# A change to a kernel

A Trainium2 kernel in raw Bass. Each change is traced through the code before it is run; then its result is given, and at the end why.

## The reference

~~~python
import numpy as np
import jax
import jax.numpy as jnp
def _softmax(x, axis=-1):
    return jax.nn.softmax(x, axis=axis)
def _gelu(x):
    return jax.nn.gelu(x, approximate=True)
def _silu(x):
    return jax.nn.silu(x)
def _sigmoid(x):
    return jax.nn.sigmoid(x)
def _layernorm(x, axis=-1, eps=1e-05):
    m = jnp.mean(x, axis=axis, keepdims=True)
    v = jnp.var(x, axis=axis, keepdims=True)
    return (x - m) / jnp.sqrt(v + eps)
def _scatter_add(tgt, idx, src, axis=0):
    return tgt.at[idx].add(src)
def _segment_sum(src, seg, n):
    return jax.ops.segment_sum(src, seg, n)
kernel_name = 'mk_adj_resnorm_d2_adj_r2_0a8c50'
def setup_inputs(seed: int=0):
    np.random.seed(seed)
    _w = jnp.asarray
    def _rec_inputs():
        import jax
        import jax.numpy as jnp
        _gk = jax.random.key(seed)
        x = -0.0003482 + 1 * jax.random.normal(jax.random.fold_in(_gk, 1), (8, 1024, 512), jnp.float32)
        _a = jax.random.bernoulli(jax.random.fold_in(_gk, 2), 0.00390625, (8, 1024, 1024))
        _a = jnp.logical_or(_a, jnp.swapaxes(_a, -1, -2))
        _a = jnp.logical_or(_a, jnp.eye(1024, dtype=bool))
        _af = _a.astype(jnp.float32)
        _af = _af * jax.random.uniform(jax.random.fold_in(_gk, 3), (8, 1024, 1024), jnp.float32, 0.05, 0.999837)
        adj = _af
        return (x, adj)
    x, adj = _rec_inputs()
    def _L0_gnn_setup():
        import jax, jax.numpy as jnp
        import numpy as np
        B, K, D = (256, 36, 512)
        N_KERNELS = 4
        OUT_DIM = 512
        OUT_PER_KERNEL = OUT_DIM // N_KERNELS
        key = jax.random.key(seed)
        k1, k2, k3, k4, k5 = jax.random.split(key, 5)
        neighbourhood_features = jax.random.normal(k1, (B, K, D), dtype=jnp.float32)
        region_relation_weights = jax.random.uniform(k2, (B, K, K), dtype=jnp.float32)
        mean_relation = jax.random.uniform(k3, (N_KERNELS,), dtype=jnp.float32)
        precision_relation = jax.random.uniform(k4, (N_KERNELS,), dtype=jnp.float32)
        bound = 1.0 / np.sqrt(D)
        W = jax.random.uniform(k5, (N_KERNELS, OUT_PER_KERNEL, D), dtype=jnp.float32, minval=-bound, maxval=bound)
        return {'neighbourhood_features': neighbourhood_features, 'region_relation_weights': region_relation_weights, 'mean_relation': mean_relation, 'precision_relation': precision_relation, 'W': W}
    _L0_gnn_all = _L0_gnn_setup()
    _L0_gnn_in = {k: v for k, v in _L0_gnn_all.items() if k in ('mean_relation', 'precision_relation', 'W')}
    del _L0_gnn_all
    def _L1_gnn_setup():
        import jax, jax.numpy as jnp
        import numpy as np
        B, N, H, E = (64, 256, 512, 4)
        BN_EPS = 1e-05
        key = jax.random.key(seed)
        ks = jax.random.split(key, 6)
        x = jax.random.normal(ks[0], (B, N, H), dtype=jnp.float32)
        adj = jax.random.uniform(ks[1], (B, N, N), dtype=jnp.float32)
        stdv = 1.0 / np.sqrt(H)
        expert_w = jax.random.uniform(ks[2], (E, H, H), minval=-stdv, maxval=stdv, dtype=jnp.float32)
        r_std = 1.0 / np.sqrt(H)
        router_w = jax.random.uniform(ks[3], (H, E), minval=-r_std, maxval=r_std, dtype=jnp.float32)
        router_b = jax.random.uniform(ks[4], (E,), minval=-r_std, maxval=r_std, dtype=jnp.float32)
        bn_gamma = jnp.ones((E, H), dtype=jnp.float32)
        bn_beta = jnp.zeros((E, H), dtype=jnp.float32)
        return {'x': x, 'adj': adj, 'router_w': router_w, 'router_b': router_b, 'expert_w': expert_w, 'bn_gamma': bn_gamma, 'bn_beta': bn_beta}
    _L1_gnn_all = _L1_gnn_setup()
    _L1_gnn_in = {k: v for k, v in _L1_gnn_all.items() if k in ('router_w', 'router_b', 'expert_w', 'bn_gamma', 'bn_beta')}
    del _L1_gnn_all
    return {'x': x, 'adj': adj, 'L0_gnn_mean_relation': _L0_gnn_in['mean_relation'], 'L0_gnn_precision_relation': _L0_gnn_in['precision_relation'], 'L0_gnn_W': _L0_gnn_in['W'], 'L1_gnn_router_w': _L1_gnn_in['router_w'], 'L1_gnn_router_b': _L1_gnn_in['router_b'], 'L1_gnn_expert_w': _L1_gnn_in['expert_w'], 'L1_gnn_bn_gamma': _L1_gnn_in['bn_gamma'], 'L1_gnn_bn_beta': _L1_gnn_in['bn_beta']}
def reference(x, adj, L0_gnn_mean_relation, L0_gnn_precision_relation, L0_gnn_W, L1_gnn_router_w, L1_gnn_router_b, L1_gnn_expert_w, L1_gnn_bn_gamma, L1_gnn_bn_beta):
    import jax
    import jax.numpy as jnp
    def _L0_gnn_ref(neighbourhood_features, region_relation_weights, mean_relation, precision_relation, W):
        import jax, jax.numpy as jnp
        import numpy as np
        B, K, D = (256, 36, 512)
        N_KERNELS = 4
        OUT_DIM = 512
        OUT_PER_KERNEL = OUT_DIM // N_KERNELS
        b, k, d = neighbourhood_features.shape
        diff = (region_relation_weights[..., None] - mean_relation) ** 2
        w = jnp.exp(-0.5 * diff / (1e-14 + precision_relation ** 2))
        w = w / jnp.sum(w, axis=-1, keepdims=True)
        ws = jnp.sum(w, axis=2)
        weighted = ws[..., None] * neighbourhood_features[:, :, None, :]
        out = jnp.einsum('bknd,nod->bkno', weighted, W)
        return out.reshape(b, k, -1)
    def _L1_gnn_ref(x, adj, router_w, router_b, expert_w, bn_gamma, bn_beta):
        import jax, jax.numpy as jnp
        import numpy as np
        B, N, H, E = (64, 256, 512, 4)
        BN_EPS = 1e-05
        scores = x.mean(axis=1) @ router_w + router_b
        top1 = jnp.argmax(scores, axis=-1)
        n_exp = expert_w.shape[0]
        W = expert_w[top1]
        support = jnp.einsum('bnh,bhk->bnk', x, W)
        out = jnp.einsum('bnm,bmk->bnk', adj, support)
        s = jax.ops.segment_sum(out.sum(axis=1), top1, num_segments=n_exp)
        ss = jax.ops.segment_sum((out * out).sum(axis=1), top1, num_segments=n_exp)
        cnt = jax.ops.segment_sum(jnp.ones_like(top1, dtype=out.dtype), top1, num_segments=n_exp) * out.shape[1]
        cnt = jnp.maximum(cnt, 1.0)[:, None]
        mean = s / cnt
        var = ss / cnt - mean * mean
        m = mean[top1][:, None, :]
        inv = jax.lax.rsqrt(var[top1][:, None, :] + BN_EPS)
        y = (out - m) * inv * bn_gamma[top1][:, None, :] + bn_beta[top1][:, None, :]
        return jax.nn.relu(y)
    x = _layernorm(x + _L0_gnn_ref(x, adj, L0_gnn_mean_relation, L0_gnn_precision_relation, L0_gnn_W), axis=-1)
    x = _layernorm(x + _L1_gnn_ref(x, adj, L1_gnn_router_w, L1_gnn_router_b, L1_gnn_expert_w, L1_gnn_bn_gamma, L1_gnn_bn_beta), axis=-1)
    return x
_drawn_inputs = setup_inputs
def setup_inputs(seed=0):
    import zlib
    import numpy as np
    out = dict(_drawn_inputs(seed))
    spreads = {'L1_gnn_bn_gamma': (1.0, 0.2), 'L1_gnn_bn_beta': (0.0, 0.1)}
    factors = {}
    for name, (base, spread) in spreads.items():
        noise = np.random.default_rng([zlib.crc32(name.encode()), seed]).standard_normal(out[name].shape)
        drawn = base * np.exp(spread * noise) if base else spread * noise
        out[name] = jnp.asarray(drawn.astype(out[name].dtype))
    for name, factor in factors.items():
        out[name] = (out[name] * factor).astype(out[name].dtype)
    return out
~~~

## The kernel

This version passes the check below. Parts that the changes do not touch are left out, as marked.

~~~python
from contextlib import ExitStack
import concourse.bass as bass
from concourse import mybir
ALU = mybir.AluOpType
ACT = mybir.ActivationFunctionType
F32 = mybir.dt.float32
F16 = mybir.dt.float16
I32 = mybir.dt.int32
AX_X = mybir.AxisListType.X
P = 128
LN_EPS = 1e-5
BN_EPS = 1e-5
SUM_SCALE = 2.0 ** 60
X_SCALE = 2.0 ** 4
# ... lines 15 to 20 stand in the diff
class Slot:
    def __init__(self, p, r, total, span=SPAN):
        self.p, self.r, self.total, self.span = p, r, total, span
        self.fixed = isinstance(p, int)
    def live(self, lag=0):
        return not self.fixed or 0 <= self.span * self.p + self.r - lag < self.total
    def mod(self, m, lag=0):
        return (self.r - lag) % m
    def div(self, m, lag=0):
        return self.p * (self.span // m) + (self.r - lag) // m
    def count(self, per=1, plus=0, lag=0):
        return self.p * (self.span * per) + (per * (self.r - lag) + plus)
def wait(eng, sem, value):
    if isinstance(value, int) and value <= 0:
        return
    eng.wait_ge(sem, value)
def held(eng, value):
    return value if isinstance(value, int) else eng.to_reg(value)
def gnn_program(nc, x, adj, mean_rel, prec_rel, w0, router_w, router_b, expert_w, gamma, beta, x1_spill,
                out_spill, out):
    NB, NR, D = x.shape
    NK = mean_rel.shape[0]
    E = expert_w.shape[0]
    T = NR // P
    C = D // P
    G = 4
    HALF = NR // 2
    TILES = NB * T
    KW = D // NK
    assert T == 8 and C == 4 and NK == 4 and HALF == 512 and KW == P and TILES % SPAN == 0
    with ExitStack() as ctx:
# ... lines 52 to 55 left out
        def sems(name, n):
            return [sem(f"{name}{i}") for i in range(n)]
        adj_in = sb("adj_in", [P, 2, NR])
        x_in = sb("x_in", [P, T, D])
        adjT = sb("adjT", [P, 2, 2, T, NR], F16)
        x1p = sb("x1p", [P, 2, 2, T, D], F16)
# ... lines 62 to 65 left out
        tot = sb("tot", [P, 2, NR])
        zT = sb("zT", [P, 2, C, HALF])
        o_stage = sb("o_stage", [P, 2, HALF])
        ident = sb("ident", [P, P])
        ones = sb("ones", [1, P])
# ... lines 71 to 77 left out
        y_stat = sb("y_stat", [P, 2, 6])
        y_mv = sb("y_mv", [P, 2, G, 2])
# ... lines 80 to 87 left out
        pad = sb("pad", [P, 1])
# ... lines 89 to 108 left out
        b_scale = sb("b_scale", [P, NB, C])
        b_bias = sb("b_bias", [P, NB, C])
        ps_adjT = ctx.enter_context(nc.psum_tensor("ps_adjT", [P, 2, 512], F32))
        ps_xT = ctx.enter_context(nc.psum_tensor("ps_xT", [P, 512], F32))
        ps_h = ctx.enter_context(nc.psum_tensor("ps_h", [P, 512], F32))
        ps_z = ctx.enter_context(nc.psum_tensor("ps_z", [P, 2, 512], F32))
        ps_o = ctx.enter_context(nc.psum_tensor("ps_o", [P, 512], F32))
        ps_s = ctx.enter_context(nc.psum_tensor("ps_s", [P, 512], F32))
        adj_landed = sems("adj_landed", 2)
        x_landed = sems("x_landed", T)
        w_landed = sem("w_landed")
        o_stored = sems("o_stored", 2)
        x1_stored = sems("x1_stored", 2)
# ... lines 122 to 124 left out
        pe_adjT, pe_xT, pe_h, pe_z, pe_o = (sem(f"pe_{k}") for k in ("adjT", "xT", "h", "z", "o"))
        pe_mean, pe_score, pe_w0, pe_hot, pe_back = (sem(f"pe_{k}") for k in ("mean", "score", "w0", "hot", "back"))
        act_sq, act_w, act_adjT, act_xT = (sem(f"act_{k}") for k in ("sq", "w", "adjT", "xT"))
        act_ln, act_rec, act_z, act_o = (sem(f"act_{k}") for k in ("ln", "rec", "z", "o"))
        act_lnv, act_rstd, act_bn, act_relu = (sem(f"act_{k}") for k in ("lnv", "rstd", "bn", "relu"))
        act_lnv2, act_rstd2, act_out = (sem(f"act_{k}") for k in ("lnv2", "rstd2", "out"))
        dve_tot, dve_ws, dve_y, dve_stat, dve_mv = (sem(f"dve_{k}") for k in ("tot", "ws", "y", "stat", "mv"))
        dve_x1, dve_ostat, dve_omv, dve_meanT = (sem(f"dve_{k}") for k in ("x1", "ostat", "omv", "meanT"))
        dve_routing, dve_oagg = sem("dve_routing"), sem("dve_oagg")
        dve_route, dve_const, dve_w0, dve_bn = (sem(f"dve_{k}") for k in ("route", "const", "w0", "bn"))
        dve_y2, dve_stat2, dve_mv2 = (sem(f"dve_{k}") for k in ("y2", "stat2", "mv2"))
# ... lines 136 to 153 stand in the diff
        def run_slots(eng, body):
            for r in range(SPAN):
                body(Slot(0, r, TILES))
            with eng.Fori(1, PAIRS) as p:
                for r in range(SPAN):
# ... lines 159 to 179 stand in the diff
        def _(sp):
            sp.dma_start(neg_mu[:], mean_rel.rearrange("(o k) -> o k", o=1).broadcast_to([P, NK])).then_inc(const_landed, 16)
            sp.dma_start(neg_alpha[:], prec_rel.rearrange("(o k) -> o k", o=1).broadcast_to([P, NK])).then_inc(const_landed, 16)
            def load_adj(s, ahead):
                squared = held(sp, s.count(4, plus=4 * (ahead - 1)))
                transposed = held(sp, s.count(2, plus=2 * (ahead - 1)))
                wait(sp, act_sq, squared)
                wait(sp, pe_adjT, transposed)
                k = s.mod(2, -ahead)
                src = adj.rearrange("b (t p) n -> (b t) p n", p=P)[s.count(1, plus=ahead)]
                sp.dma_start(adj_in[:, k, :], src).then_inc(adj_landed[k], 16)
            def load_x(s, ahead):
                if s.mod(G, T - ahead) == 0 and s.live(T - ahead):
                    split = held(sp, s.count(1, plus=G, lag=T - ahead))
                    stored = held(sp, s.div(T, T - ahead) * 16 + 16)
                    wait(sp, pool_x1, split)
                    wait(sp, x1_stored[s.mod(T, T - ahead) // G], stored)
                k = s.mod(T, -ahead)
                src = x.rearrange("b (t p) n -> (b t) p n", p=P)[s.count(1, plus=ahead)]
                sp.dma_start(x_in[:, k, :], src).then_inc(x_landed[k], 16)
            for k in range(2):
                sp.dma_start(adj_in[:, k, :], adj[0, k * P:(k + 1) * P, :]).then_inc(adj_landed[k], 16)
                sp.dma_start(x_in[:, k, :], x[0, k * P:(k + 1) * P, :]).then_inc(x_landed[k], 16)
                if k == 0:
                    sp.dma_start(wgt[:, 1, :, 0:D], w0.rearrange("n o d -> o n d")).then_inc(w0_landed, 16)
            sp.dma_start(rw[:], router_w.rearrange("(c p) e -> p c e", p=P)).then_inc(const_landed, 16)
            sp.dma_start(rb[:], router_b.rearrange("(o e) -> o e", o=1)).then_inc(const_landed, 16)
            def body(s):
                fetch = s.mod(T, C_LAG) == 0 and s.live(C_LAG)
                if fetch:
                    routed = held(sp, s.div(T, C_LAG) + 1)
                    used = held(sp, s.count(1, lag=C_LAG))
                    wait(sp, dve_route, routed)
                    wait(sp, pe_o, used)
                if s.live(-2):
                    load_x(s, 2)
                if fetch:
                    m = s.mod(2 * T, C_LAG) // T
                    e = sp.value_load(sc_int[0:1, m:m + 1], min_val=0, max_val=E - 1)
                    sp.dma_start(w_sel[:], expert_w.rearrange("e (c p) k -> e p c k", p=P)[e]).then_inc(w_landed, 16)
                if s.live(-2):
                    load_adj(s, 2)
            for r in range(SPAN):
                body(Slot(0, r, TILES))
            with sp.Fori(1, PAIRS - 1) as p:
                for r in range(SPAN):
                    body(Slot(p, r, TILES))
# ... lines 227 to 264 stand in the diff
            pool.wait_ge(pool_const, 1)
            nc.gpsimd.affine_select(out=ident[:], in_=ident[:], compare_op=ALU.not_equal, fill=1.0, base=0,
                                    pattern=[[-1, P]], channel_multiplier=1).then_inc(pool_const, 1)
# ... lines 268 to 272 left out
            def body(s):
                if s.mod(G) == 1 and s.live(G + 1):
                    pool.wait_ge(dve_x1, s.count(1, lag=1))
                    g = s.mod(SPAN, G + 1) // G
# ... lines 277 to 284 stand in the diff
                        pool.wait_ge(pool_hi, s.count(1, plus=t - h * G + 1, lag=G + 1))
                        nc.gpsimd.tensor_tensor(x1p[:, m, 1, t, :], x_in[:, t, :], x1p[:, m, 0, t, :],
                                                ALU.subtract).then_inc(pool_x1, 1)
                if s.live(C_LAG + 1) and not kept(s):
                    pool.wait_ge(act_o, s.count(1, plus=1, lag=C_LAG + 1))
                    k = s.mod(4, C_LAG + 1)
                    half = s.mod(T, C_LAG + 1) // 4
                    dst = out_spill.rearrange("b (c p) n -> b c p n", p=P)[
                        s.div(T, C_LAG + 1), k, :, half * HALF:(half + 1) * HALF]
                    pool.dma_start(dst, o_stage[:, k % 2, :]).then_inc(o_stored[k % 2], 16)
            run_slots(pool, body)
            def shifts(s):
                for g in range(2):
                    r = s.mod(2) * 2 + g
                    pool.wait_ge(act_rstd2, s.count(2, plus=g + 1))
                    wait(pool, act_out, s.count(T, plus=g * G, lag=2) + G)
# ... lines 301 to 307 stand in the diff
            act.wait_ge(dve_const, 2)
            def body(s):
                if s.live(C_LAG + 1):
# ... lines 311 to 321 stand in the diff
                    wait(act, dve_ws, s.count(NK, plus=-NK))
                    if s.fixed and s.p == 0 and s.r == 1:
                        act.wait_ge(pe_w0, C)
                    def square(k):
                        nc.scalar.activation(wgt[:, m, k, :], adj_in[:, a, :], ACT.Square,
                                             bias=neg_mu[:, k:k + 1]).then_inc(act_sq, 1)
                    def weigh(k):
                        act.wait_ge(act_sq, s.count(4, plus=k + 1))
# ... lines 330 to 335 stand in the diff
                    nc.scalar.activation(xT[:, m, 0, :, :].rearrange("p c n -> p (c n)"), ps_xT[:],
                                         ACT.Copy, scale=X_SCALE).then_inc(act_xT, 1)
                    weigh(0)
# ... lines 339 to 344 left out
                    if t % 4 == 0:
                        wait(act, pe_z, s.count(1, plus=-12))
                    for h in range(2):
                        act.wait_ge(pe_adjT, s.count(2, plus=h + 1))
                        nc.scalar.activation(adjT[:, b, 0, 4 * h:4 * h + 4, t * P:(t + 1) * P],
                                             ps_adjT[:, h, :].rearrange("p (c n) -> p c n", c=4),
                                             ACT.Copy, scale=ADJ_SCALE).then_inc(act_adjT, 1)
                if s.live(B_LAG):
                    u, half, k = s.mod(2, B_LAG), s.mod(T, B_LAG) // 4, s.mod(4, B_LAG)
                    act.wait_ge(pe_z, s.count(1, plus=1, lag=B_LAG))
                    if k == 0:
                        wait(act, pe_o, s.count(1, plus=-4, lag=B_LAG))
                    nc.scalar.activation(zT[:, half, k, :], ps_z[:, u, :], ACT.Copy,
                                         scale=1.0 / (ADJ_SCALE * X1_SCALE)).then_inc(act_z, 1)
                if s.mod(G) == 0 and s.live(G):
                    g = s.mod(2 * G, G) // G
                    act.wait_ge(dve_mv, s.count(1))
                    nc.scalar.activation(ln_var[:], y_mv[:, g, :, 1], ACT.Ln, bias=eps_x1[:, 0:1],
# ... lines 363 to 373 stand in the diff
            act.wait_ge(act_bn, 1)
            nc.scalar.activation(e_scale[:], e_lnv[:], ACT.Exp, scale=-0.5).then_inc(act_bn, 1)
# ... lines 376 to 392 stand in the diff
                    r = s.mod(2, lag) * 2 + g
                    act.wait_ge(dve_mv2, s.count(T, plus=(g + 1) * G, lag=lag))
                    nc.scalar.activation(r_var[:, r, :], r_mv[:, r, :, 1], ACT.Ln, bias=eps_out[:, 0:1]).then_inc(act_lnv2, 1)
                    act.wait_ge(act_lnv2, s.count(2, plus=g + 1, lag=lag))
# ... lines 397 to 403 stand in the diff
                        nc.scalar.activation(row, row, ACT.Identity, bias=r_nmr[:, r, t:t + 1],
                                             scale=r_std[:, r, t:t + 1]).then_inc(act_out, 1)
            def rows(s):
                relu(s, (0, 1))
                scales(s, 2, 1)
                relu(s, (2, 3))
                norm(s, 2, 1, range(0, 3))
# ... lines 411 to 421 stand in the diff
            v.memset(eps_out[:], LN_EPS * X1_SCALE ** 2)
            dve.wait_ge(const_landed, 64)
            v.tensor_tensor(neg_alpha[:], neg_alpha[:], neg_alpha[:], ALU.mult).then_inc(dve_w0, 1)
# ... lines 425 to 431 left out
            for c in range(C):
                dve.wait_ge(pe_w0, c + 1)
                v.tensor_scalar(w0T[:, 0, c, :], ps_adjT[:, c % 2, :], W0_SCALE, None, ALU.mult).then_inc(dve_w0, 1)
                dve.wait_ge(dve_w0, 2 * c + 3)
                v.scalar_tensor_tensor(out=w0T[:, 1, c, :], in0=ps_adjT[:, c % 2, :], scalar=W0_SCALE,
                                       in1=w0T[:, 0, c, :], op0=ALU.mult, op1=ALU.subtract).then_inc(dve_w0, 1)
            def body(s):
                m, j, t = s.mod(2), s.mod(2, 1), s.mod(T, 1)
                if s.live():
                    dve.wait_ge(act_w, s.count(4, plus=2))
                    v.tensor_tensor(tot[:, m, :], wgt[:, m, 0, :], wgt[:, m, 1, :], ALU.add).then_inc(dve_tot, 1)
                    dve.wait_ge(act_xT, s.count(1, plus=1))
# ... lines 444 to 465 stand in the diff
                        dve.wait_ge(act_adjT, s.count(2, plus=h + 1))
                        v.scalar_tensor_tensor(out=adjT[:, b, 1, 4 * h:4 * h + 4, t * P:(t + 1) * P],
# ... lines 468 to 480 stand in the diff
                        last.then_inc(dve_oagg, 1)
                        dve.wait_ge(dve_oagg, s.div(T, C_LAG + 1) + 1)
# ... lines 483 to 488 stand in the diff
                    dve.wait_ge(act_rstd, s.div(G))
                    for t in range(G):
                        row = x_in[:, h * G + t, :]
                        v.tensor_scalar(row, row, y_mv[:, g, t, 0:1], rstd[:, g, t:t + 1],
                                        ALU.subtract, ALU.mult).then_inc(dve_x1, 1)
                if s.mod(T) == 3 and s.live(T):
                    dve.wait_ge(pe_mean, s.div(T))
                    v.tensor_scalar(meanT[:], ps_s[:, 0:C], 1.0 / (NR * X1_SCALE), None, ALU.mult).then_inc(dve_meanT, 1)
                if s.live():
                    j, t = s.mod(2), s.mod(T)
                    dve.wait_ge(act_rec, s.count(1, plus=1))
                    for k in range(NK):
                        v.scalar_tensor_tensor(out=wgt[:, j, k, :], in0=wgt[:, j, k, :], scalar=SUM_SCALE / (X_SCALE * W0_SCALE),
                                                      in1=tot[:, j, :], op0=ALU.mult, op1=ALU.mult,
                                                      accum_out=wsum[:, j, k:k + 1]).then_inc(dve_ws, 1)
                    dve.wait_ge(pe_h, s.count(1, plus=1))
                    dve.wait_ge(x_landed[t], s.div(T) * 16 + 16)
                    for k in range(NK):
                        f = slice(k * KW, (k + 1) * KW)
                        dve.wait_ge(dve_ws, s.count(NK, plus=k + 1))
                        v_y = v.scalar_tensor_tensor(out=x_in[:, t, f], in0=ps_h[:, f], scalar=wsum[:, j, k:k + 1],
                                                     in1=x_in[:, t, f], op0=ALU.mult, op1=ALU.add)
# ... lines 511 to 539 left out
            for e in range(E):
                prod = bn_a[:, e * NB * C * 2:(e + 1) * NB * C * 2].rearrange("p (k b) -> p k b", b=NB)
                last = v.tensor_tensor(prod, o_mv[:].rearrange("p b c s -> p (c s) b"),
# ... lines 543 to 550 left out
            for e in range(E):
                last = v.tensor_scalar(e_sum[:, e, :], e_sum[:, e, :], e_cnt[:, e:e + 1], None, ALU.mult)
# ... lines 553 to 565 left out
            for e_val, b_val in ((e_scale, b_scale), (e_bias, b_bias)):
                for c in range(C):
                    last = v.tensor_tensor(bn_a[:, c * NB * E:(c + 1) * NB * E].rearrange("p (b e) -> p b e", b=NB),
                                           hot[:], e_val[:, :, c].rearrange("p (o e) -> p o e", o=1)
                                           .broadcast_to([P, NB, E]), ALU.mult)
                then(last)
                then(v.tensor_reduce(b_val[:].rearrange("p b c -> p c b"),
                                     bn_a[:, 0:C * NB * E].rearrange("p (c b e) -> p c b e", c=C, b=NB),
                                     AX_X, ALU.add))
            assert done[0] == BN_DONE
# ... lines 576 to 588 stand in the diff
                    if s.live(two):
                        dve.wait_ge(dve_stat2, s.count(T, plus=t - 1))
                        if (t - 2) % G == 0:
                            wait(dve, act_out, s.count(T, plus=t - 2 - 3 * G))
# ... lines 593 to 606 stand in the diff
            PARTS = ((0, 0), (0, 1), (1, 0))
            pe.wait_ge(pool_const, 2)
            pe.wait_ge(w0_landed, 16)
            for c in range(C):
                if c >= 2:
                    pe.wait_ge(dve_w0, 2 * c)
                for n in range(NK):
                    last = te.transpose(ps_adjT[:, c % 2, n * P:(n + 1) * P],
                                        wgt[:, 1, n, c * P:(c + 1) * P], ident[:])
                last.then_inc(pe_w0, 1)
            pe.wait_ge(dve_w0, 2 + 2 * C)
            pe.wait_ge(dve_const, 3)
            def body(s):
                if s.live():
                    a, m = s.mod(2), s.mod(2)
                    pe.wait_ge(adj_landed[a], s.div(2) * 16 + 16)
                    for h in range(2):
                        wait(pe, dve_adjT, s.count(2, plus=h - 1))
                        for c in range(4):
                            j = 4 * h + c
                            last = te.transpose(ps_adjT[:, h, c * P:(c + 1) * P], adj_in[:, a, j * P:(j + 1) * P], ident[:])
                        last.then_inc(pe_adjT, 1)
                    pe.wait_ge(x_landed[s.mod(T)], s.div(T) * 16 + 16)
                    wait(pe, dve_xT, s.count(1))
                    for c in range(C):
                        last = te.transpose(ps_xT[:, c * P:(c + 1) * P], x_in[:, s.mod(T), c * P:(c + 1) * P], ident[:])
                    last.then_inc(pe_xT, 1)
                if s.live(B_LAG):
                    b, half, k = s.mod(2 * T, B_LAG) // T, s.mod(T, B_LAG) // 4, s.mod(4, B_LAG)
                    if s.mod(T, B_LAG) == 0:
# ... lines 637 to 639 left out
                        for c in range(C):
                            for t in range(T):
                                for part in range(2):
                                    last = te.matmul(ps_s[:, c:c + 1], x1p[:, b, part, t, c * P:(c + 1) * P],
# ... lines 644 to 647 left out
                    for t in range(T):
                        for i, (left, right) in enumerate(PARTS):
                            last = te.matmul(ps_z[:, s.mod(2, B_LAG), :], x1p[:, b, left, t, k * P:(k + 1) * P],
# ... lines 651 to 653 left out
                if s.live(C_LAG):
                    half, k = s.mod(T, C_LAG) // 4, s.mod(4, C_LAG)
                    if s.mod(T, C_LAG) == 0:
                        pe.wait_ge(w_landed, s.div(T, C_LAG) * 16 + 16)
                    if k == 0:
                        pe.wait_ge(act_z, s.count(1, plus=4, lag=C_LAG))
                    wait(pe, act_o, s.count(1, lag=C_LAG))
                    for c in range(C):
                        last = te.matmul(ps_o[:], w_sel[:, c, k * P:(k + 1) * P], zT[:, half, c, :],
                                         start=(c == 0), stop=(c == C - 1))
                    last.then_inc(pe_o, 1)
                if s.live():
                    pe.wait_ge(dve_xT, s.count(1, plus=1))
                    wait(pe, dve_y, s.count(1))
                    for c in range(C):
                        for i, (left, right) in enumerate(PARTS):
                            last = te.matmul(ps_h[:], xT[:, s.mod(2), left, c, :], w0T[:, right, c, :],
                                             start=(c + i == 0), stop=(c == C - 1 and i == 2))
                    last.then_inc(pe_h, 1)
                if s.mod(T) == 3 and s.live(T):
                    pe.wait_ge(dve_meanT, s.div(T))
                    for c in range(C):
                        last = te.matmul(ps_s[0:1, 8:8 + E], meanT[:, c:c + 1], rw[:, c, :],
                                         start=(c == 0), stop=(c == C - 1))
                    last.then_inc(pe_score, 1)
            run_slots(pe, body)
            pe.wait_ge(dve_route, NB)
# ... lines 681 to 694 stand in the diff
    import numpy as _np
    import concourse.bacc as _bacc
    from concourse import mybir as _mybir
# ... lines 698 to 704 left out
    nb, rows, width = inputs['x'].shape
    x1_spill = nc.dram_tensor("x1_spill", (nb, rows, width), F32, kind="Internal").ap()
    out_spill = nc.dram_tensor("out_spill", (nb, width, rows), F32, kind="Internal").ap()
    out = nc.dram_tensor("out_0_dram", (nb, rows, width), F32, kind="ExternalOutput").ap()
    gnn_program(nc, *args, x1_spill, out_spill, out)
    r = _run(nc, [arrays], core_ids=[0])
    return r.results[0]["out_0_dram"]
~~~

## The check

Each version is built for the chip and then run in the instruction-level simulator with its race detector on. The run must end, and the outputs must be finite and agree with the reference within bounds. A version can fail by a data race, a semaphore race, a deadlock, NaN or inf, wrong values, a read of memory that it has not written, or a refusal by the build. The simulator fills memory that was never written with NaN and refuses most reads of bytes that still belong to an earlier tile. The race detector takes semaphore waits and drains, with what follows from them, as order. Queue order serves between TensorE's matmuls and transposes, except in the row-tile case below; on another engine it does not order a compute instruction's write after an earlier compute instruction's read, whatever the distance. It also counts as data races, when nothing orders them, two engines on one PSUM bank and 32-partition quadrant, reads included; two matmuls from different row tiles of one tiling mode into one bank and quadrant; and two Pool instructions in which different Q7 cores both read or both write the same 16 partitions, the cores being counted from each operand's start partition. A wait on an engine's compute instruction covers its earlier compute instructions. Most reads of SBUF or PSUM bytes last written under another tensor's name are refused, padding included.

## Change 1, to the kernel above

~~~diff
--- before.py
+++ after.py
@@ -15,6 +15,7 @@
 W0_SCALE = 2.0 ** 8
 ADJ_SCALE = 2.0 ** 10
 X1_SCALE = 2.0 ** 8
+RING = 5
 SPAN = 16
 B_LAG = 10
 C_LAG = 14
@@ -136,18 +137,19 @@
         pool_nmr = sem("pool_nmr")
         dve_xT, dve_adjT = sem("dve_xT"), sem("dve_adjT")
         pool_const, pool_hi, pool_x1 = sem("pool_const"), sem("pool_hi"), sem("pool_x1")
-        o_back, x1_back, y_stored = sems("o_back", 4), sems("x1_back", 4), sems("y_stored", 4)
+        o_back, x1_back, y_stored = (sems(name, RING) for name in ("o_back", "x1_back", "y_stored"))
         wgt_flat = wgt[:].rearrange("p a k n -> p (a k n)")
         adjT_flat = adjT[:].rearrange("p a h t n -> p (a h t n)").bitcast(F32)
         x1p_flat = x1p[:].rearrange("p a h t n -> p (a h t n)").bitcast(F32)
         bn_a = tot[:, 0, 0:2 * NB * C * E]
         BUF = T * D
-        areas = [wgt_flat[:, 0:BUF], x_in[:].rearrange("p t n -> p (t n)"),
-                 adjT_flat[:, 0:BUF], adjT_flat[:, BUF:2 * BUF],
-                 wgt_flat[:, BUF:2 * BUF], x1p_flat[:, 0:BUF],
-                 adjT_flat[:, 2 * BUF:3 * BUF], adjT_flat[:, 3 * BUF:4 * BUF]]
-        o_buf = [areas[2 * i].rearrange("p (c n) -> p c n", c=C) for i in range(4)]
-        y_buf = [areas[2 * i + 1].rearrange("p (t n) -> p t n", t=T) for i in range(4)]
+        areas = [(wgt_flat[:, BUF:2 * BUF], x_in[:].rearrange("p t n -> p (t n)")),
+                 (wgt_flat[:, 0:BUF], adjT_flat[:, 0:BUF]),
+                 (adjT_flat[:, BUF:2 * BUF], x1p_flat[:, 0:BUF]),
+                 (adjT_flat[:, 2 * BUF:3 * BUF], adjT_flat[:, 3 * BUF:4 * BUF]),
+                 (x1p_flat[:, BUF:2 * BUF], zT[:].rearrange("p h c n -> p (h c n)"))]
+        o_buf = [o.rearrange("p (c n) -> p c n", c=C) for o, _ in areas]
+        y_buf = [y.rearrange("p (t n) -> p t n", t=T) for _, y in areas]
         ps_y = [ps_adjT[:, 0, :], ps_adjT[:, 1, :], ps_xT[:], ps_h[:]]
         PAIRS = TILES // SPAN
         LAST = TILES + C_LAG + 1
@@ -159,21 +161,22 @@
                     body(Slot(p, r, TILES))
             for n in range(TILES, LAST):
                 body(Slot(PAIRS, n - TILES, TILES))
-        def run_steps(eng, body, last):
-            for i in range(4):
-                body(Slot(0, i, NB, 4))
-            with eng.Fori(1, NB // 4) as q:
-                for i in range(4):
-                    body(Slot(q, i, NB, 4))
-            for i in range(last):
-                body(Slot(NB // 4, i, NB, 4))
+        def run_steps(body, last):
+            for n in range(NB + last):
+                body(Slot(0, n, NB, NB))
         def batch_of(s, lag=0):
-            return NB - 1 if s.fixed and 4 * s.p + s.r == lag else s.count(1, plus=-1, lag=lag)
-        def kept(unit):
-            return unit.fixed and SPAN * unit.p + unit.r - (C_LAG + 1) >= TILES - T
+            n = s.r - lag
+            return NB - 1 - n if n < 2 else n - 2
+        def landed(sems_, s, lag=0):
+            return sems_[s.mod(RING, lag)], s.div(RING, lag) * 16 + (16 if s.mod(RING, lag) else 0)
+        def kept(s):
+            return s.fixed and s.p == PAIRS
         def out_unit(s):
             half, k = s.mod(T, C_LAG + 1) // 4, s.mod(4, C_LAG + 1)
-            return o_buf[0][:, k, half * HALF:(half + 1) * HALF] if kept(s) else o_stage[:, k % 2, :]
+            if kept(s):
+                pair = 0 if s.div(T, C_LAG + 1) == NB - 1 else 1
+                return o_buf[pair][:, k, half * HALF:(half + 1) * HALF]
+            return o_stage[:, k % 2, :]
         BN_VAR, BN_DONE = 10, 18
         block = ctx.enter_context(nc.Block())
         @block.sync
@@ -227,38 +230,40 @@
             for n in range(TILES - SPAN, LAST):
                 body(Slot(n // SPAN, n % SPAN, TILES))
             def last_pass(s):
-                if s.live():
-                    i, b = s.mod(4), batch_of(s)
-                    first = s.fixed and s.p == 0
-                    load = not (first and i == 0)
-                    if load:
-                        if first:
-                            sp.wait_ge(pe_z, TILES if i == 3 else TILES - T)
-                            if i == 2:
-                                sp.wait_ge(dve_ws, NK * TILES)
-                        else:
-                            sp.wait_ge(pe_back, s.count(T, lag=3))
-                            if i > 0:
-                                sp.wait_ge(o_back[i], s.div(4) * 16)
-                        for k in range(2):
-                            sp.wait_ge(o_stored[k], s.count(64))
-                            sp.wait_ge(x1_stored[k], s.count(16))
-                        sp.dma_start(o_buf[i], out_spill.rearrange("b (c p) n -> b p c n", p=P)[b]).then_inc(o_back[i], 16)
-                if s.live(4):
-                    j = s.mod(4)
+                n, b = s.r, batch_of(s)
+                i = s.mod(RING)
+                if n == 1:
+                    sp.wait_ge(o_stored[0], (TILES - 2 * T) * 8 + 16)
+                    sp.wait_ge(dve_ws, NK * (TILES - 1))
+                    sp.dma_start(o_buf[i][:, 0, 0:HALF], out_spill[b, 0:P, 0:HALF]).then_inc(o_back[i], 16)
+                elif 1 < n < NB:
+                    if n < RING:
+                        sp.wait_ge(pe_z, TILES - T if n == 2 else TILES)
+                    else:
+                        sp.wait_ge(pe_back, (n - RING + 1) * T)
+                        wait(sp, *landed(o_back, s, RING))
+                    for k in range(2):
+                        sp.wait_ge(o_stored[k], (b + 1) * T * 8)
+                    sp.dma_start(o_buf[i], out_spill.rearrange("b (c p) n -> b p c n", p=P)[b]).then_inc(o_back[i], 16)
+                if s.live(RING):
                     for g in range(2):
-                        sp.wait_ge(act_out, s.count(T, plus=(g + 1) * G, lag=4))
-                        dst = out.rearrange("b (g t p) n -> b g p t n", g=2, p=P)[batch_of(s, 4), g]
-                        sp.dma_start(dst, y_buf[j][:, g * G:(g + 1) * G, :]).then_inc(y_stored[j], 16)
-                if s.live() and load:
-                    if not first:
-                        sp.wait_ge(y_stored[i], s.div(4) * 32)
-                        if i > 0:
-                            sp.wait_ge(x1_back[i], s.div(4) * 16)
+                        sp.wait_ge(act_out, s.count(T, plus=(g + 1) * G, lag=RING))
+                        dst = out.rearrange("b (g t p) n -> b g p t n", g=2, p=P)[batch_of(s, RING), g]
+                        sp.dma_start(dst, y_buf[i][:, g * G:(g + 1) * G, :]).then_inc(y_stored[i], 16)
+                if 0 < n < NB:
+                    if n >= RING:
+                        sp.wait_ge(y_stored[i], 32)
+                        wait(sp, *landed(x1_back, s, RING))
+                    elif n == 4:
+                        sp.wait_ge(pe_o, TILES)
+                    elif n == 1:
+                        sp.wait_ge(pe_z, TILES - T)
+                    for k in range(2):
+                        sp.wait_ge(x1_stored[k], (b + 1) * 16)
                     sp.dma_start(y_buf[i], x1_spill.rearrange("b (t p) n -> b p t n", p=P)[b]).then_inc(x1_back[i], 16)
-            run_steps(sp, last_pass, 4)
-            for i in range(4):
-                sp.wait_ge(y_stored[i], NB // 4 * 32)
+            run_steps(last_pass, RING)
+            for i in range(RING):
+                sp.wait_ge(y_stored[i], len(range(i, NB, RING)) * 32)
         @block.gpsimd
         def _(pool):
             nc.gpsimd.memset(ident[:], 0.0).then_inc(pool_const, 1)
@@ -277,8 +282,9 @@
                     h, m = g % 2, g // 2
                     if h == 0:
                         wait(pool, pe_z, s.count(1, plus=-T, lag=G + 1))
-                    dst = x1_spill.rearrange("b (g t p) n -> (b g) p t n", g=2, p=P)[s.div(G, G + 1)]
-                    pool.dma_start(dst, x_in[:, h * G:(h + 1) * G, :]).then_inc(x1_stored[h], 16)
+                    if not (s.fixed and s.p == PAIRS):
+                        dst = x1_spill.rearrange("b (g t p) n -> (b g) p t n", g=2, p=P)[s.div(G, G + 1)]
+                        pool.dma_start(dst, x_in[:, h * G:(h + 1) * G, :]).then_inc(x1_stored[h], 16)
                     for t in range(h * G, (h + 1) * G):
                         nc.gpsimd.tensor_scalar(x1p[:, m, 0, t, :], x_in[:, t, :], 1.0, 1.0, ALU.mult,
                                                 ALU.mult).then_inc(pool_hi, 1)
@@ -301,7 +307,7 @@
                     nc.gpsimd.tensor_tensor(r_nmr[:, r, :], r_mv[:, r, :, 0], r_std[:, r, :], ALU.mult).then_inc(pool_nmr, 1)
                     pool.wait_ge(pool_nmr, s.count(4, plus=2 * g + 1))
                     nc.gpsimd.tensor_scalar(r_nmr[:, r, :], r_nmr[:, r, :], -1.0, 1.0, ALU.mult, ALU.mult).then_inc(pool_nmr, 1)
-            run_steps(pool, shifts, 0)
+            run_steps(shifts, 0)
         @block.scalar
         def _(act):
             nc.scalar.preload_act_table_set("natural_log_exp_and_others")
@@ -311,11 +317,20 @@
                     k = s.mod(4, C_LAG + 1)
                     act.wait_ge(pe_o, s.count(1, plus=1, lag=C_LAG + 1))
                     if kept(s):
-                        act.wait_ge(dve_ws, NK * TILES)
+                        act.wait_ge(dve_ws, NK * (TILES if s.div(T, C_LAG + 1) == NB - 1 else TILES - 1))
                     else:
                         wait(act, o_stored[k % 2], s.div(2, C_LAG + 1) * 16)
                         wait(act, dve_ostat, s.count(1, lag=C_LAG + 1))
                     nc.scalar.activation(out_unit(s), ps_o[:], ACT.Copy).then_inc(act_o, 1)
+                def sum_reciprocal():
+                    if s.live(1):
+                        j = s.mod(2, 1)
+                        act.wait_ge(dve_tot, s.count(3))
+                        nc.scalar.activation(tot[:, j, :], tot[:, j, :], ACT.Ln, scale=SUM_SCALE).then_inc(act_ln, 1)
+                        act.wait_ge(act_ln, s.count(1))
+                        nc.scalar.activation(tot[:, j, :], tot[:, j, :], ACT.Exp, scale=-1.0).then_inc(act_rec, 1)
+                if not s.live():
+                    sum_reciprocal()
                 if s.live():
                     a, m = s.mod(2), s.mod(2)
                     act.wait_ge(adj_landed[a], s.div(2) * 16 + 16)
@@ -330,6 +345,7 @@
                         nc.scalar.activation(wgt[:, m, k, :], wgt[:, m, k, :], ACT.Exp,
                                              scale=neg_alpha[:, k:k + 1]).then_inc(act_w, 1)
                     square(0)
+                    sum_reciprocal()
                     square(1)
                     act.wait_ge(pe_xT, s.count(1, plus=1))
                     wait(act, pe_h, s.count(1, plus=-1))
@@ -363,11 +379,6 @@
                                          scale=X1_SCALE ** -2).then_inc(act_lnv, 1)
                     act.wait_ge(act_lnv, s.div(G))
                     nc.scalar.activation(rstd[:, g, :], ln_var[:], ACT.Exp, scale=-0.5).then_inc(act_rstd, 1)
-                if s.live():
-                    act.wait_ge(dve_tot, s.count(3, plus=3))
-                    nc.scalar.activation(tot[:, m, :], tot[:, m, :], ACT.Ln, scale=SUM_SCALE).then_inc(act_ln, 1)
-                    act.wait_ge(act_ln, s.count(1, plus=1))
-                    nc.scalar.activation(tot[:, m, :], tot[:, m, :], ACT.Exp, scale=-1.0).then_inc(act_rec, 1)
             run_slots(act, body)
             act.wait_ge(dve_bn, BN_VAR)
             nc.scalar.activation(e_lnv[:], e_sq[:], ACT.Ln, bias=eps_bn[:, 0:1]).then_inc(act_bn, 1)
@@ -376,17 +387,14 @@
             act.wait_ge(dve_bn, BN_DONE)
             def relu(s, chunks):
                 if s.live():
-                    i = s.mod(4)
+                    i = s.mod(RING)
                     if chunks[0] == 0:
-                        if s.fixed and s.p == 0 and i == 0:
-                            act.wait_ge(act_o, TILES)
-                        else:
-                            act.wait_ge(o_back[i], s.div(4) * 16 + (16 if i else 0))
-                    at = batch_of(s) * C
+                        wait(act, act_o, TILES if s.r < 2 else 0)
+                        wait(act, *landed(o_back, s))
                     for k in chunks:
                         nc.scalar.activation(o_buf[i][:, k, :], o_buf[i][:, k, :], ACT.Relu,
-                                             bias=b_bias[:].rearrange("p b c -> p (b c)")[:, bass.ds(at + k, 1)],
-                                             scale=b_scale[:].rearrange("p b c -> p (b c)")[:, bass.ds(at + k, 1)],
+                                             bias=b_bias[:, batch_of(s), k:k + 1],
+                                             scale=b_scale[:, batch_of(s), k:k + 1],
                                              ).then_inc(act_relu, 1)
             def scales(s, lag, g):
                 if s.live(lag):
@@ -397,7 +405,7 @@
                     nc.scalar.activation(r_std[:, r, :], r_var[:, r, :], ACT.Exp, scale=-0.5).then_inc(act_rstd2, 1)
             def norm(s, lag, g, tiles):
                 if s.live(lag):
-                    i, r = s.mod(4, lag), s.mod(2, lag) * 2 + g
+                    i, r = s.mod(RING, lag), s.mod(2, lag) * 2 + g
                     act.wait_ge(pool_nmr, s.count(4, plus=2 * g + 2, lag=lag))
                     for t in tiles:
                         row = y_buf[i][:, g * G + t, :]
@@ -411,11 +419,11 @@
                 scales(s, 1, 0)
                 norm(s, 2, 1, range(3, 4))
                 norm(s, 1, 0, range(0, 4))
-            run_steps(act, rows, 2)
+            run_steps(rows, 2)
         @block.vector
         def _(dve):
             v = nc.vector
-            v.memset(ones[:], 1.0)
+            v.memset(ones[:], 1.0).then_inc(dve_ostat, 1)
             v.memset(ones_h[:], 1.0)
             v.memset(eps_x1[:], LN_EPS * X1_SCALE ** -2)
             v.memset(eps_bn[:], BN_EPS)
@@ -444,22 +452,27 @@
                     v.scalar_tensor_tensor(out=xT[:, m, 1, :, :].rearrange("p c n -> p (c n)"), in0=ps_xT[:],
                                            scalar=X_SCALE, in1=xT[:, m, 0, :, :].rearrange("p c n -> p (c n)"),
                                            op0=ALU.mult, op1=ALU.subtract).then_inc(dve_xT, 1)
-                if s.live(1):
-                    dve.wait_ge(dve_y, s.count(1))
-                    v.bn_stats(y_stat[:, j, :], x_in[:, t, :]).then_inc(dve_stat, 1)
+                def y_stats():
+                    if s.live(1):
+                        dve.wait_ge(dve_y, s.count(1))
+                        v.bn_stats(y_stat[:, j, :], x_in[:, t, :]).then_inc(dve_stat, 1)
+                def y_mean_var():
+                    if s.live(1):
+                        v.bn_aggr(y_mv[:, s.mod(2 * G, 1) // G, s.mod(G, 1), :], y_stat[:, j, :]).then_inc(dve_mv, 1)
+                early = s.mod(G) == 0 and s.live()
+                if early:
+                    y_stats()
                 if s.live():
                     dve.wait_ge(act_w, s.count(4, plus=3))
                     dve.wait_ge(dve_tot, s.count(3, plus=1))
+                    if early and s.live(1):
+                        dve.wait_ge(dve_stat, s.count(1))
                     v.tensor_tensor(tot[:, m, :], tot[:, m, :], wgt[:, m, 2, :], ALU.add).then_inc(dve_tot, 1)
-                    if s.live(1):
-                        dve.wait_ge(dve_stat, s.count(1))
+                    if early:
+                        y_mean_var()
                     dve.wait_ge(act_w, s.count(4, plus=4))
                     dve.wait_ge(dve_tot, s.count(3, plus=2))
                     v.tensor_tensor(tot[:, m, :], tot[:, m, :], wgt[:, m, 3, :], ALU.add).then_inc(dve_tot, 1)
-                if s.live(1):
-                    if not s.live():
-                        dve.wait_ge(dve_stat, s.count(1))
-                    v.bn_aggr(y_mv[:, s.mod(2 * G, 1) // G, s.mod(G, 1), :], y_stat[:, j, :]).then_inc(dve_mv, 1)
                 if s.live():
                     b, t = s.mod(2 * T) // T, s.mod(T)
                     for h in range(2):
@@ -468,13 +481,15 @@
                                                in0=ps_adjT[:, h, :].rearrange("p (c n) -> p c n", c=4), scalar=ADJ_SCALE,
                                                in1=adjT[:, b, 0, 4 * h:4 * h + 4, t * P:(t + 1) * P],
                                                op0=ALU.mult, op1=ALU.subtract).then_inc(dve_adjT, 1)
+                if not early:
+                    y_stats()
                 if s.live(C_LAG + 1):
                     half, k = s.mod(T, C_LAG + 1) // 4, s.mod(4, C_LAG + 1)
                     m = s.mod(2 * T, C_LAG + 1) // T
                     dve.wait_ge(act_o, s.count(1, plus=1, lag=C_LAG + 1))
                     v.bn_stats(o_stat[:, m, k, half, :], out_unit(s)).then_inc(dve_ostat, 1)
                     if half == 1 and k == 3:
-                        dve.wait_ge(dve_ostat, s.count(1, plus=1, lag=C_LAG + 1))
+                        dve.wait_ge(dve_ostat, s.count(1, plus=2, lag=C_LAG + 1))
                         v.memset(pad[:], 0.0)
                         for c in range(C):
                             last = v.bn_aggr(o_agg[:, c, :], o_stat[:, m, c, :, :].rearrange("p h s -> p (h s)"))
@@ -483,6 +498,10 @@
                         v.tensor_copy(o_mv[:].rearrange("p b c s -> p (b c s)")[
                             :, bass.ds(s.div(T, C_LAG + 1) * (2 * C), 2 * C)],
                             o_agg[:].rearrange("p c s -> p (c s)")).then_inc(dve_omv, 1)
+                if not early and s.live(1):
+                    dve.wait_ge(dve_stat, s.count(1))
+                    v.memset(pad[:], 0.0)
+                    y_mean_var()
                 if s.mod(G) == 0 and s.live(G):
                     g, h = s.mod(2 * G, G) // G, s.mod(T, G) // G
                     dve.wait_ge(dve_mv, s.count(1))
@@ -576,13 +595,12 @@
             def rows(s):
                 for t in range(T):
                     if s.live():
-                        i = s.mod(4)
                         if t == 0:
-                            if s.fixed and s.p == 0 and i == 0:
+                            if s.r == 0:
                                 dve.wait_ge(dve_x1, TILES)
-                            else:
-                                dve.wait_ge(x1_back[i], s.div(4) * 16 + (16 if i else 0))
-                        row = y_buf[i][:, t, :]
+                                dve.wait_ge(x1_stored[0], NB * 16)
+                            wait(dve, *landed(x1_back, s))
+                        row = y_buf[s.mod(RING)][:, t, :]
                         dve.wait_ge(pe_back, s.count(T, plus=t + 1))
                         v.tensor_tensor(row, ps_y[t % 4], row, ALU.add).then_inc(dve_y2, 1)
                     one, two = (1 if t < 1 else 0), (1 if t < 2 else 0)
@@ -593,14 +611,14 @@
                     if s.live(one):
                         dve.wait_ge(dve_y2, s.count(T, plus=t))
                         wait(dve, dve_mv2, s.count(T, plus=t - 2))
-                        v.bn_stats(y_stat[:, (t - 1) % 2, :], y_buf[s.mod(4, one)][:, (t - 1) % T, :]).then_inc(dve_stat2, 1)
+                        v.bn_stats(y_stat[:, (t - 1) % 2, :], y_buf[s.mod(RING, one)][:, (t - 1) % T, :]).then_inc(dve_stat2, 1)
                     elif s.live(two):
                         v.memset(pad[:], 0.0)
                     if s.live(two):
                         v.bn_aggr(r_mv[:, s.mod(2, two) * 2 + (t - 2) % T // G, (t - 2) % G, :], y_stat[:, t % 2, :]).then_inc(dve_mv2, 1)
                     if not s.live() and t == 1:
                         return
-            run_steps(dve, rows, 1)
+            run_steps(rows, 1)
         @block.tensor
         def _(pe):
             te = nc.tensor
@@ -681,14 +699,14 @@
             te.matmul(ps_s[:, 64:64 + NB * E], ones[0:1, :], hot_row[:].rearrange("o b e -> o (b e)"),
                       start=True, stop=True).then_inc(pe_hot, 1)
             def rows(s):
-                i = s.mod(4)
+                i = s.mod(RING)
                 pe.wait_ge(act_relu, s.count(C, plus=C))
                 for t in range(T):
                     wait(pe, dve_y2, s.count(T, plus=t - 3))
                     for c in range(C):
                         last = te.transpose(ps_y[t % 4][:, c * P:(c + 1) * P], o_buf[i][:, c, t * P:(t + 1) * P], ident[:])
                     last.then_inc(pe_back, 1)
-            run_steps(pe, rows, 0)
+            run_steps(rows, 0)
 _INS = ['x', 'adj', 'L0_gnn_mean_relation', 'L0_gnn_precision_relation', 'L0_gnn_W', 'L1_gnn_router_w',
         'L1_gnn_router_b', 'L1_gnn_expert_w', 'L1_gnn_bn_gamma', 'L1_gnn_bn_beta']
 def kernel(**inputs):
~~~

### Trace

Step 1. Hunks in order.
- RING = 5 added; o_back, x1_back, y_stored become five semaphores each.
- `areas` becomes five pairs over wgt, x_in, adjT, x1p and zT.
- `run_steps` is unrolled; `batch_of`, `kept` and `out_unit` are rewritten and `landed` is added. Now every drain unit (p == PAIRS) is kept.
- sync `last_pass` is rewritten with new waits.
- Pool skips the x1 spill at p == PAIRS.
- Scalar: the Ln/Exp of tot moves to the next slot, after `square(0)`.
- Vector: `ones` memset increments dve_ostat; y statistics move; `rows` waits change.
- Tensor: ring index.

Step 2. Sizes: NB = 8, T = 8, TILES = 64, PAIRS = 4, LAST = 79. Drain slots are n = 64..78 with Slot(4, r), r = 0..14. The output unit is n-15 = 49..63. Batch 6 is units 48..55 and batch 7 is 56..63. Unit 48 is processed at n = 63, Slot(3,15), so it is not kept: it goes to o_stage and is spilled. Then `n == 1` reloads `out_spill[b, 0:P, 0:HALF]` with b = batch_of = 6: unit 48 has k = 0, half = 0. That matches o_buf[1][:, 0, 0:HALF].

Step 3. `kept` pair: `s.div(T, 15) == NB - 1` with p = 4: 4*2 + (r-15)//8. For r = 0..6, -15..-9 over 8 gives -2, so 6; r = 7..14 gives -1, so 7. Pair 1 for batch 6, pair 0 for batch 7. batch_of n=0 is 7 and n=1 is 6. Consistent. In Fori slots `s.fixed` is False. For p = 0, fixed but p is not PAIRS. Good.

Step 4. Areas. wgt is [P,2,4,NR] F32 by `wgt[:, 1, :, 0:D]` and flat size 8192, with BUF = 4096: area 0 is slot m = 1, area 1 is slot m = 0. x1p flat as F32 is 2*2*8*512/2 = 8192 words, so two BUFs, one per m. adjT is 2*2*8*1024/2 = 16384, four BUFs, two per b. zT is 2*4*512 = 4096. All sizes fit.

Step 5. Is wgt free when the kept write lands? At n = 64, unit 49 writes wgt m = 0 (pair 1). The last users of m = 0 are tile 62, with dve_ws up to NK*63 = 252. Wait `NK * (TILES - 1)` covers weight products of tiles 0..62. Does DVE make that before act needs it? dve_ws for tile 62 occurs in DVE slot 62. Fine. Tile 63 uses m = 1: pair 0, wait 256. DVE slot 63's ws needs act_rec for tile 63, count 64, which now comes from the act slot 64 `sum_reciprocal`.

Step 6. Does the moved reciprocal deadlock? In slot n, ACT does C part, then (if live) square(0), then Ln/Exp for tile n-1, then square(1), and so on. DVE slot n needs act_rec >= n+1 (`s.count(1, plus=1)`) at the end of its slot, supplied by ACT slot n+1. ACT slot n+1 before that point waits: pe_o for unit n+1-15, o_stored[k % 2], dve_ostat of count(1, lag=15) = n+1-15, adj_landed, `dve_ws >= NK*(n+1)-NK = 4n`, meaning tiles up to n-1, and in slot 1 also pe_w0. DVE slot n-1 supplies it. dve_tot >= 3(n+1) = 3n+3 comes from DVE slot n before its rec wait. pe_o unit n-14 comes in PE slot n (C_LAG), before pe_h of slot n. It needs act_z up to n-10, from ACT slot n-1, and act_o up to n-14 count, i.e. units ..n-15, from ACT slot n. Fine. adj_landed for tile n+1: sp loads it in body n-1, waiting `act_sq >= 4n` and pe_adjT >= 2n (tiles to n-1). Fine. load_x for tile n+1 waits on pool_x1 of earlier groups: checked next.

Step 7. load_x(s,2) in slot n-1 loads tile n+1, when tile n-7 ends group start ((n-7) mod 4 == 0); split = n-7+4 = n-3 and needs pool_x1 for tiles up to n-4, stored group. Pool acts at slot with mod 4 == 1, waiting dve_x1 >= count lag 1 = n'-1. DVE x1 for group up to n'-2 is made at slot n'-1 (mod 4 == 0), needing act_rstd in ACT slot n'-1. With n = 7: tile 8, split 4, group 0 at DVE slot 4. DVE slot 4 x1 needs act_rstd, ACT slot 4 end, needing dve_mv >= 4: at slot 4 `early` gives stats of tile 3. Good.

Step 8. ACT slot 4: dve_mv wait is at the slot's end; ACT did adjT copies before, weigh(2), weigh(3) in the left-out lines or before it. DVE slot 4 early: wait dve_y >= 4 (count(1), tiles 0..3) from DVE slot 3, which waits act_rec >= 4 from ACT slot 4 after square(0). ACT slot 4 requires dve_ws >= 12: slots 0..2. Good. Then DVE slot 4's act_w wait is for tile 4; tot add; y_mean_var increments mv. No cycle. The tot buffer: ACT Ln on tot[:, j] of tile 3 (m = 1) while DVE slot 4 writes tot m = 0. wgt of m: ACT slot n+1 squares write wgt[m(n+1)], while tile n's products use the other. square(0) of n+1 needs dve_ws 4n, tile n-1 done. Good. tot[m] first add of tile n+2 follows dve_ws of n on DVE, and DVE waits act_rec then.

Is the write of tot in slot n+2 after the wsum reads of slot n on DVE itself? In slot n the y loop waits `dve_ws >= s.count(NK, plus=k+1)` through k = 3, so it is ordered.

Step 9. ACT adj release: `act_sq >= 4n` covers Square only; unchanged. act_ln count: `act_ln >= s.count(1)` at slot n = n, tile n-1's Ln is the n-th. Good. act_rec n. dve_tot >= 3n. At n = 64, Slot(4,0) not live: `s.live(1)` true, sum_reciprocal runs after the C part. But the C part at n = 64 is kept and waits dve_ws >= 4*63 = 252: tile 62, from DVE slot 62, needing act_rec 63, ACT slot 63. Fine. Unit 56 at r = 7 waits 256. Fine.

Step 10. ACT C part dve_ostat: `wait(act, dve_ostat, s.count(1, lag=15))` for unit u requires u; dve_ostat now is offset by one from the `ones` memset, so value u means memset plus bn_stats of units 0..u-2. Purpose: o_stage[k%2] was read by unit u-2's bn_stats. With u, units 0..u-2 done: u-1 bn_stats increments, which is exactly unit u-2 included. Previously the same wait covered u-1. Semantically sufficient. The memset is DVE first, ordered in queue before; a semaphore incremented by one engine. o_stored[k%2] >= div(2)*16 covers the DMA reads of u-2. Good. The DVE aggregate uses plus=2: units 0..u plus one. Good.

Step 11. Deadlock from o-stat move: DVE slot n order: adjT, y_stats(tile n-1), bn_stats of unit n-15 waiting act_o n-14, from ACT slot n start. ACT slot n start needs dve_ostat n-15, from DVE slot n-1. Good.

Step 12. y_stat j = s.mod(2,1). For non-early: bn_stats into y_stat[:, j], then bn_aggr after `dve_stat >= n`. y_mv slot [mod(8,1)//4, mod(4,1)] for tile n-1. Write-after-read: y_stat[j] rewritten two slots later; bn_aggr inc dve_mv, awaited only at mod 4 == 0 (`dve_mv >= s.count(1)`). Test the one case nearest: slot n's rewrite of y_stat[j] against the aggr of slot n-2. The products whose dve_ws increments are awaited at the end of slots n-2 and n-1 sit after that aggr on the same engine, and a wait on a compute instruction covers that engine's earlier compute instructions. Closed. The late path puts a `pad` memset and a dve_stat wait before bn_aggr.

Step 13. The longer chain: DVE slot n now depends on ACT slot n+1, hence on pe_o of unit n-14 in PE slot n. PE's C part there needs act_z = n-10, which ACT slot n-1 gives, and w_landed, which SP fetches at the same slot. The fetch needs dve_route; the lines that make the route are left out, but pe_score is issued at slot 8b+11 against a fetch at 8b+14. The printed lines show no cycle.

Step 14. Spill totals. Units 0..48 are spilled: 25 even units give o_stored[0] = 400, and `(64-16)*8+16` is 400. Odd gives 384; the largest later wait is (5+1)*64 = 384. Each store on one semaphore is issued after the previous completed, through ACT's o_stored wait, so no partial count can mix. x1: Pool's last group (tiles 60..63) comes at n = 65 and is skipped; x1_stored[0] = 128, x1_stored[1] = 112. SP needs at most (6+1)*16 = 112 on both. DVE waits `NB * 16` only on [0]. Closed.

Step 15. Batch 7 stays in x_in. Pool still reads x_in at n = 65 for the split; DVE overwrites it only after pe_back, which follows act_relu, the normalisation and pe_z = 64, and that matmul follows pool_x1. Ordered.

Step 16. Loads into reused areas. n=1: y_buf[1] is adjT b = 0, first part, waits pe_z 56 (batch 6, even). o_buf[1] quarter waits dve_ws 252. n=2: adjT b = 0 second part and x1p m = 0, pe_z 56; the mean matmuls precede on PE. n=3: adjT b = 1, pe_z 64. n=4: x1p m = 1, pe_z 64; zT, pe_o 64. All last readers are covered.

Step 17. Second trip, n = 5..7: o_buf waits pe_back 8, 16, 24, which are the transposes of steps 0, 1, 2; y_buf waits y_stored 32. `landed`: n=5 gives 16 on slot 0 (its first load), n=6 and 7 give 32, n=1..4 give 16, n=0 gives 0 and is skipped. The old loads awaited by lag 5 are 0, 16, 16. Stores for n = 5..12 wait act_out 8(n-5)+4 and +8; ACT makes step 0's eight by its step 2. Final y_stored is 64 for slots 0..2, 32 for 3 and 4, as `len(range(i, NB, RING)) * 32` yields.

Step 18. ACT step 1 reads o_buf[1]: quarter by DMA (o_back[1] 16), the rest by its own copies (act_o 64). DVE's bn_stats reads of those areas precede dve_bn DONE, which ACT awaits before relu. Every byte has a writer. `b_bias[:, batch_of(s), k:k+1]` is a legal [P, 1] operand. DVE rows use the ring index for both stats and add, so the data match.

Step 19. Weighing. No fault was found in the printed lines. Residual risk is in left-out lines that might wait on dve_ostat, now one higher, or on the route. The riskiest new access is ACT's early write of batch 6 into wgt slot 0 at n = 64; `act.wait_ge(dve_ws, NK * (TILES if s.div(T, C_LAG + 1) == NB - 1 else TILES - 1))` closes it. The forecast is a pass.

Verdict before the run: it passes the check (chance of passing: 85 in 100).

### Result

The version produced NaN or inf.

~~~text
NonfiniteError: x1p has 9223 nonfinite elements, 14.07318115234375%
~~~

## Trying a fix

The message's 9223 of 14.07318% makes 65536 elements: one [P, D] tile of `x1p`, likely Pool's fp16 split. The nested `y_stats()` reads `t` when called. DVE first sets `t` to `s.mod(T, 1)`, but the live adjacency block rebinds it to `s.mod(T)`, and the change now calls `y_stats()` after that. In slot 1, `y_mv` for tile 0 therefore gets raw tile 1's statistics. Raw variance is near 1, while row 0 holds x plus a large relation-weighted sum, so `rstd` near 256 leaves values past fp16's range. Live slots outside multiples of four all do this. A repair must keep the previous tile's index at either call place; taking it inside `y_stats` does so and keeps the moved order. `j` is rebound only after both helpers.

~~~diff
--- before.py
+++ after.py
@@ -456,5 +456,5 @@
                     if s.live(1):
                         dve.wait_ge(dve_y, s.count(1))
-                        v.bn_stats(y_stat[:, j, :], x_in[:, t, :]).then_inc(dve_stat, 1)
+                        v.bn_stats(y_stat[:, j, :], x_in[:, s.mod(T, 1), :]).then_inc(dve_stat, 1)
                 def y_mean_var():
                     if s.live(1):
~~~

Slot n now reads row (n-1) mod 8, whose four writes are covered by the `dve_y` wait, and stores its mean and variance under tile n-1. Early and drain calls keep the row they already had. No count, wait or byte of space changes. The remaining risk is a second fault hidden by the early stop, above all in the rewritten last pass and its five buffer pairs, whose printed waits appear to hold. Chance of passing: 85 in 100.

The patched version passed the check.

The pass confirms that the source row was the fault and that nothing hidden behind it fails this check; the patched version was not run on a chip. The patch cures the fault: `bn_stats` now reads the row whose statistics `y_mv` stores. It adds no wait and gives up no part of the change. The variance near 1 and the `rstd` near 256 are reasoning that the run did not measure.

## Why change 1 failed

A nested Python function looks up a free name when it is called, not when it is defined; that rule of the language decides the case. In the kernel before the change the `bn_stats` line stood inline, ahead of `b, t = s.mod(2 * T) // T, s.mod(T)`, so its `t` was still `s.mod(T, 1)`. The emitted instruction names the wrong row, so a chip would get wrong statistics too.

The trace in hindsight. Step 12 went wrong. It says "For non-early: bn_stats into y_stat[:, j], then bn_aggr" and checks only the destination index and the order of accesses, not which row the source `x_in[:, t, :]` names. Step 7's early call does precede the rebinding, so its "stats" are the right tile's. Running slot 1 by hand gives t = 1 where `s.mod(T, 1)` is 0. Step 11 placed "y_stats(tile n-1)" in the moved position on the same assumption, and step 19's "No fault was found in the printed lines" fell with it. Step 11 is also off by one slot where it takes dve_ostat n-15 "from DVE slot n-1": with the increment of the `ones` memset that count is reached after unit n-17, in DVE slot n-2, which only makes the wait easier to meet. Steps 16 and 18 call the part of `o_buf[1]` that the DMA loads a quarter; `o_buf[i][:, 0, 0:HALF]` is 512 of 4096 words per partition, an eighth, and the waits they name do not depend on that size.

To carry over. When inline code of a kernel builder is wrapped in a nested function and called later, look up every free name's value at each call, since an assignment between definition and call changes the operand emitted.
